# A change to a kernel

A Trainium2 kernel in Tile. Each change is traced through the code before it is run; then its result is given, and at the end why.

## The inputs

The reference program's inputs, by name, type and shape:

~~~text
x: float32 [128, 128, 256]
adj: float32 [128, 128, 128]
L0_gnn_w_se: float32 [3, 256]
L0_gnn_b_se: float32 [3]
L0_gnn_conv1_w: float32 [256, 256, 1]
L0_gnn_bn1_g: float32 [256]
L0_gnn_bn1_b: float32 [256]
L0_gnn_bn1_m: float32 [256]
L0_gnn_bn1_v: float32 [256]
L0_gnn_conv2_w: float32 [256, 256, 17]
L0_gnn_bn2_g: float32 [256]
L0_gnn_bn2_b: float32 [256]
L0_gnn_bn2_m: float32 [256]
L0_gnn_bn2_v: float32 [256]
L0_gnn_w_msg: float32 [256, 256]
L0_gnn_b_msg: float32 [256]
L0_gnn_w_ih: float32 [768, 512]
L0_gnn_b_ih: float32 [768]
L0_gnn_w_hh: float32 [768, 256]
L0_gnn_b_hh: float32 [768]
L1_gnn_W1: float32 [5, 256, 512]
L1_gnn_b1: float32 [5, 512]
L1_gnn_W2: float32 [5, 512, 256]
L1_gnn_b2: float32 [5, 256]
L1_gnn_fusion_w: float32 [5]
~~~

## The kernel

This version passes the check below. Parts that the changes do not touch are left out, as marked.

~~~python
from contextlib import ExitStack
import numpy as np
import concourse.bass as bass
import concourse.tile as tile
from concourse import mybir
from concourse._compat import with_exitstack
FP = mybir.dt.float32
AF = mybir.ActivationFunctionType
ALU = mybir.AluOpType
PSUM = bass.MemoryType.PSUM
DRAM = bass.MemoryType.DRAM
B, N, D = 128, 128, 256
TAPS, PAD = 17, 8
HID = 512
EPS = 1e-5
P = 128
GB = 4
NQ = B // GB
F = 48
OB = F - TAPS + 1
NB = N // OB
BG = P // NB
BQ = BG // GB
NBAT = B // BG
NF = F // 2 - 1
NSLOT = 72
HB = NB // 2 * F
SB = 16
QS = SB // GB
NBLK = B // SB
GROUPS = [list(range(25)), list(range(9)), [0, 9, 10, 11, 12, 13, 14],
          [6, 7, 8, 12, 13, 14], [3, 4, 5, 9, 10, 11]]
NG = len(GROUPS)
SIZES = [len(g) for g in GROUPS]
OFFS = [sum(SIZES[:i]) for i in range(NG)]
NR = sum(SIZES)
NN = 25
RP = 64
WIDE = 32
def _runs():
    out = []
    for g, nodes in enumerate(GROUPS):
        i = 0
        while i < len(nodes):
            j = i
            while j + 1 < len(nodes) and nodes[j + 1] == nodes[j] + 1:
                j += 1
            out.append((OFFS[g] + i, nodes[i], j - i + 1))
            i = j + 1
    return out
# ... lines 51 to 53 left out
    tap = np.zeros((TAPS, NSLOT))
# ... lines 55 to 82 left out
    fwd, inv, tap = _fourier()
# ... lines 84 to 103 left out
        for role, factors in roles.items():
# ... lines 105 to 120 left out
    at, o = {}, 0
    for name, a in parts.items():
        at[name] = (o, o + a.shape[1])
        o += a.shape[1]
    return np.concatenate(list(parts.values()), 1).astype(np.float32), at
CONSTS, CAT = _constants()
VECS = [("bn1_g", 2), ("bn1_b", 2), ("bn1_m", 2), ("bn1_v", 2), ("bn2_g", 2), ("bn2_b", 2),
# ... lines 128 to 132 left out
NVEC = _o
class Lane:
    def __init__(self, programs, ahead=1, weight=1.0):
        self.waiting, self.ahead, self.weight = list(programs), ahead, weight
        self.running = []
        self.done = 0.0
    def fill(self, now):
        while self.waiting and len(self.running) < self.ahead:
            self.running.append([self.waiting.pop(0), now])
        return bool(self.running)
    def first(self):
        return min(self.running, key=lambda r: r[1])
class Order:
    def __init__(self):
        self.now = 0.0
    def run(self, *lanes, until=None):
        for lane in lanes:
            lane.done = 0.0
        while True:
            live = [lane for lane in lanes if lane.fill(self.now)]
            if not live or (until is not None and until not in live):
                return
            live.sort(key=lambda lane: lane.done / lane.weight)
            picks = [(lane, lane.first()) for lane in live]
            lane, r = next((p for p in picks if p[1][1] <= self.now),
                           min(picks, key=lambda p: p[1][1]))
            self.now = max(self.now, r[1])
            step = next(r[0], None)
            if step is None:
                lane.running.remove(r)
                continue
            self.now += step[0]
            lane.done += step[0]
            r[1] = self.now + step[1]
@with_exitstack
def kernel_body(ctx: ExitStack, tc: tile.TileContext, x, adj, consts, vecs, w_se, conv1_w,
# ... lines 169 to 171 left out
    dr = ctx.enter_context(tc.tile_pool(name="dr", bufs=1, space=DRAM))
    cp = ctx.enter_context(tc.tile_pool(name="cp", bufs=1))
    wp = ctx.enter_context(tc.tile_pool(name="wp", bufs=1))
    f2 = ctx.enter_context(tc.tile_pool(name="f2", bufs=2))
    pacc = ctx.enter_context(tc.tile_pool(name="pacc", bufs=4, space=PSUM))
    ptmp = ctx.enter_context(tc.tile_pool(name="ptmp", bufs=4, space=PSUM))
    hTd = [dr.tile([P, 2, 512], FP, name=f"hTd{q}") for q in range(NQ)]
    wfd = dr.tile([NSLOT, D, D], FP, name="wfd")
    yd = [dr.tile([P, F, D], FP, name=f"yd{b}") for b in range(NBAT)]
    x1d = [dr.tile([SB, WIDE, D], FP, name=f"x1d{b}") for b in range(NBLK)]
    cst = cp.tile([P, CONSTS.shape[1]], FP, name="cst")
    nc.scalar.dma_start(out=cst, in_=consts)
    vec = cp.tile([P, NVEC], FP, name="vec")
    nc.scalar.dma_start(out=vec, in_=vecs)
    def c(name):
        a, b = CAT[name]
        return cst[:, a:b]
    def v(name, i=None):
        a, b = VAT[name]
        return vec[:, a:b] if i is None else vec[:, a + i:a + i + 1]
    ident = c("ident")
    fwd, inv = c("fwd"), c("inv")
    def weight(pool, src, shape, pattern, name, eng, **kw):
        t = pool.tile(shape, FP, name=name)
        eng.dma_start(out=t, in_=src.rearrange(pattern, p=P, **kw))
        return t
    c1w = weight(wp, conv1_w, [P, 2, D], "(k p) o -> p k o", "c1w", nc.scalar)
    wse = weight(wp, w_se, [P, 2, 67], "(k p) o -> p k o", "wse", nc.scalar)
    wmsg = weight(wp, w_msg, [P, 2, D], "(k p) o -> p k o", "wmsg", nc.scalar)
    bmsg = cp.tile([P, D], FP, name="bmsg")
    nc.scalar.dma_start(out=bmsg, in_=b_msg.partition_broadcast(P))
    scl, sft = {}, {}
    for bn in ("bn1", "bn2"):
        s = cp.tile([P, 2], FP, name=f"s_{bn}")
        nc.vector.tensor_scalar(s, v(bn + "_v"), EPS, None, op0=ALU.add)
        nc.gpsimd.tensor_tensor(s, s, c("mhalf")[:, :2], ALU.pow)
        nc.vector.tensor_mul(s, s, v(bn + "_g"))
        t = cp.tile([P, 2], FP, name=f"t_{bn}")
        nc.vector.tensor_mul(t, v(bn + "_m"), s)
        nc.vector.tensor_sub(t, v(bn + "_b"), t)
        scl[bn], sft[bn] = s, t
    brz = cp.tile([P, 4], FP, name="brz")
    nc.vector.tensor_add(brz, v("b_ih")[:, 0:4], v("b_hh")[:, 0:4])
    prow = ptmp.tile([P, 4, P], FP, tag="tmp", name="prow")
    for i, a in enumerate((scl["bn1"][:, 0:1], scl["bn1"][:, 1:2], sft["bn1"][:, 0:1],
                           sft["bn1"][:, 1:2])):
        wide = f2.tile([P, P], FP, tag="wide", name=f"wide{i}")
        nc.vector.tensor_copy(wide, a.to_broadcast([P, P]))
        nc.tensor.matmul(prow[:, i], wide, ident, start=True, stop=True)
    brow = cp.tile([P, D], FP, name="brow")
    nc.vector.tensor_copy(brow, prow[:, 2:4].rearrange("p a c -> p (a c)"))
    for k in range(2):
        nc.vector.tensor_mul(c1w[:, k], c1w[:, k], prow[:, 0:2].rearrange("p a c -> p (a c)"))
    wse9 = wp.tile([P, 2, WIDE], FP, name="wse9")
    nc.vector.memset(wse9, 0.0)
    for role in range(3):
        nc.vector.tensor_copy(wse9[:, :, 3 * role:3 * role + 3], wse[:, :, :3])
    pbs = ptmp.tile([P, 512], FP, tag="tmp", name="pbs")
    nc.tensor.matmul(pbs[:, :1], c("sel"), v("b_se"), start=True, stop=True)
    bse = cp.tile([P, 1], FP, name="bse")
    nc.vector.tensor_copy(bse, pbs[:, :1])
    emb = c("emb")
    embb = cp.tile([P, 4], FP, name="embb")
    nc.vector.scalar_tensor_tensor(embb, emb[:, 4:8], bse, emb[:, 8:12],
                                   op0=ALU.mult, op1=ALU.add)
    def layernorm(dst, src, tag):
        st = f2.tile([P, 4, 6], FP, tag=tag + "st", name="st")
        mv = f2.tile([P, 4, 2], FP, tag=tag + "mv", name="mv")
        rs = f2.tile([P, 4], FP, tag=tag + "rs", name="rs")
        for t in range(4):
            nc.vector.bn_stats(st[:, t], src[:, t])
            nc.vector.bn_aggr(mv[:, t], st[:, t])
        nc.vector.tensor_scalar(rs, mv[:, :, 1], EPS, None, op0=ALU.add)
        nc.gpsimd.tensor_tensor(rs, rs, c("mhalf")[:, :4], ALU.pow)
        for t in range(4):
            nc.vector.tensor_scalar(dst[:, t], src[:, t], mv[:, t, 0:1], rs[:, t:t + 1],
                                    op0=ALU.subtract, op1=ALU.mult)
    lab = ExitStack()
    ab = lab.enter_context(tc.tile_pool(name="ab", bufs=2, side="right"))
    xf = lab.enter_context(tc.tile_pool(name="xf", bufs=1, side="right"))
    X = xf.tile([P, 2, F, P], FP, name="X")
    XA, LOADED, A_DONE, B_DONE, G_DONE, C_DONE = {}, set(), set(), set(), {-1}, set()
    def load_x(t, q):
        for j in range(GB):
            nc.sync.dma_start(out=t[j * WIDE:(j + 1) * WIDE],
                              in_=x[q * GB + j].rearrange("(t n) c -> n t c", n=WIDE))
    def load_xa(q):
        LOADED.add(q)
        XA[q] = ab.tile([P, 4, D], FP, tag="xa", name=f"xa{q}", bufs=3)
        load_x(XA[q], q)
    def stage_a(q):
        while q // BQ and q // BQ - 1 not in B_DONE:
            yield 0.0, 1.0
        for n in (q, q + 1):
            if n not in LOADED and n < NQ and n // BQ == q // BQ:
                load_xa(n)
        yield 0.0, 3.0 if q % BQ == 0 else 0.0
        xn = XA.pop(q)
        layernorm(xn, xn, "a")
        yield 0.0, 8.0
        hT = ab.tile([P, 2, 512], FP, tag="hTa", name=f"hTa{q}")
        for cc in range(2):
            ph = ptmp.tile([P, 4, GB, WIDE], FP, tag="tmp", name=f"ph{q}_{cc}")
            for t in range(4):
                nc.tensor.transpose(ph[:, t].rearrange("p j n -> p (j n)"),
                                    xn[:, t, cc * P:(cc + 1) * P], ident)
            nc.scalar.activation(
                hT[:, cc].rearrange("p (j t n) -> p t j n", j=GB, t=4), ph, AF.Relu)
        yield 0.9, 2.5
        nc.gpsimd.dma_start(out=hTd[q], in_=hT)
        h1 = ab.tile([P, GB, D], FP, tag="h1", name=f"h1{q}")
        for h in range(2):
            pc = ptmp.tile([P, 2, D], FP, tag="tmp", name=f"pc{q}_{h}")
            for i in range(2):
                for k in range(2):
                    nc.tensor.matmul(pc[:, i], hT[:, k, (2 * h + i) * N:(2 * h + i + 1) * N],
                                     c1w[:, k], start=(k == 0), stop=(k == 1))
            s = slice(2 * h, 2 * h + 2)
            nc.vector.tensor_tensor(h1[:, s], pc, brow[:, None, :].to_broadcast([P, 2, D]),
                                    ALU.add)
            nc.gpsimd.tensor_scalar(h1[:, s], h1[:, s], 0.0, None, op0=ALU.max)
            yield 1.75, 2.5 * h
        for h in range(2):
            for k in range(2):
                pf = ptmp.tile([P, 2, D], FP, tag="tmp", name=f"pf{q}_{k}_{h}")
                for i in range(2):
                    nc.tensor.matmul(pf[:, i, :F * NB], h1[:, 2 * h + i, k * P:(k + 1) * P],
                                     fwd, start=True, stop=True)
                g0 = (q % BQ * GB + 2 * h) * NB
                dst = X[:, k, :, g0:g0 + 2 * NB].rearrange("p f (g b) -> p f g b", b=NB)
                src = pf[:, :, :F * NB].rearrange("p g (f b) -> p f g b", b=NB)
                if k == 0:
                    nc.vector.tensor_copy(dst, src)
                else:
                    nc.scalar.activation(dst, src, AF.Copy)
            yield 1.3, 0.0
        A_DONE.add(q)
    def load_taps(tw):
        wts = []
        for n in range(4):
            wt = tw.tile([P, 16, D], FP, tag="wt", name=f"wt{n}", bufs=4)
            src = conv2_w.rearrange("(r n i) t o -> n t r i o", r=4, n=4)[n]
            for r in range(4):
                nc.sync.dma_start(out=wt[32 * r:32 * r + 16], in_=src[:16, r])
            nc.sync.dma_start(out=wt[16::32], in_=src[16])
            wts.append(wt)
        return wts
    def tap_weights(tw, wts):
        for n in range(4):
            for m in range(8):
                st = tw.tile([NSLOT, 4, 512], FP, tag="ws", name=f"ws{n}_{m}")
                for r in range(4):
                    pw = pacc.tile([P, 512], FP, tag="acc", name=f"pw{n}_{m}_{r}")
                    rows = slice(32 * r, 32 * r + TAPS)
                    nc.tensor.matmul(
                        pw[:NSLOT], c("tap")[rows],
                        wts[n][rows, 2 * m:2 * m + 2].rearrange("t i o -> t (i o)"),
                        start=True, stop=True)
                    if r == 3:
                        nc.vector.tensor_copy(st[:, r], pw[:NSLOT])
                    else:
                        nc.scalar.activation(st[:, r], pw[:NSLOT], AF.Copy)
                i0 = 16 * n + 2 * m
                nc.gpsimd.dma_start(
                    out=wfd.rearrange("s (r i) o -> s r i o", r=4)[:, :, i0:i0 + 2],
                    in_=st.rearrange("s r (i o) -> s r i o", i=2))
                yield 0.9, 1.2
    def stage_b(bat):
        while not all(q in A_DONE for q in range(bat * BQ, (bat + 1) * BQ)):
            yield 0.0, 0.5
        WF = {}
        def load_w(f):
            w = WF[f] = xf.tile([P, 2, 3, D], FP, tag="wf", name=f"wf{bat}_{f}", bufs=3)
            a, n = (0, 2) if f == 0 else (3 * f - 1, 3)
            for k in range(2):
                nc.sync.dma_start(out=w[:, k, :n],
                                  in_=wfd[a:a + n, k * P:(k + 1) * P].rearrange("s p o -> p s o"))
        XS = {}
        def add_x(f):
            XS[f] = xf.tile([P, 2, P], FP, tag="xs", name=f"xs{bat}_{f}", bufs=3)
            nc.gpsimd.tensor_tensor(XS[f], X[:, :, 2 * f], X[:, :, 2 * f + 1], ALU.add)
        for f in range(2):
            load_w(f)
        add_x(1)
        yield 0.0, 2.0
        late = None
        for f in range(NF + 1):
            if f + 2 <= NF:
                load_w(f + 2)
                add_x(f + 2)
            w = WF.pop(f)
            y = xf.tile([P, 2, D], FP, tag="y", name=f"y{bat}_{f}", bufs=3)
            if f == 0:
                pa = pacc.tile([P, 2, D], FP, tag="acc", name=f"pa{bat}_{f}")
                for s in range(2):
                    for k in range(2):
                        nc.tensor.matmul(pa[:, s], X[:, k, s], w[:, k, s],
                                         start=(k == 0), stop=(k == 1))
                nc.vector.tensor_copy(y, pa)
            else:
                pa = pacc.tile([P, D], FP, tag="acc", name=f"pa{bat}_{f}")
                pb = pacc.tile([P, 2, D], FP, tag="acc", name=f"pb{bat}_{f}")
                xs = XS.pop(f)
                for k in range(2):
                    nc.tensor.matmul(pa, xs[:, k], w[:, k, 0], start=(k == 0), stop=(k == 1))
                for s, part in ((0, 1), (1, 0)):
                    for k in range(2):
                        nc.tensor.matmul(pb[:, s], X[:, k, 2 * f + part], w[:, k, 1 + s],
                                         start=(k == 0), stop=(k == 1))
                pac = f2.tile([P, D], FP, tag="pac", name=f"pac{bat}_{f}")
                nc.scalar.activation(pac, pa, AF.Copy)
                nc.vector.tensor_tensor(y, pac[:, None, :].to_broadcast([P, 2, D]), pb, ALU.add)
            if late is not None:
                nc.gpsimd.dma_start(out=yd[bat][:, 2 * f - 2:2 * f], in_=late)
            late = y
            yield 1.7 if f == 0 else 2.6, 1.0
        nc.gpsimd.dma_start(out=yd[bat][:, F - 2:F], in_=late)
        B_DONE.add(bat)
    IN, X1 = {}, {}
    def load_c(q):
        hT = io.tile([P, 2, 512], FP, tag="hT", name=f"hT{q}")
        nc.sync.dma_start(out=hT, in_=hTd[q])
        ad = io.tile([P, GB, N], FP, tag="adj", name=f"adj{q}")
        nc.sync.dma_start(out=ad, in_=adj[q * GB:(q + 1) * GB].rearrange("b n m -> n b m"))
        IN[q] = [hT, ad]
    def load_c2(q):
        yt = io.tile([HB, 2 * GB, D], FP, tag="yt", name=f"yt{q}")
        x0 = q % BQ * 2 * GB
        nc.sync.dma_start(
            out=yt, in_=yd[q // BQ].rearrange("(x b) f c -> (b f) x c", b=NB // 2)
            [:, x0:x0 + 2 * GB])
        xt = io.tile([P, 4, D], FP, tag="xt", name=f"xt{q}")
        load_x(xt, q)
        IN[q] += [yt, xt]
    def stage_c(q):
        while q - 1 not in G_DONE:
            yield 0.0, 0.5
        if q == 0:
            load_c(0)
            yield 0.0, 4.0
        hT, ad = IN[q][:2]
        if q + 1 < NQ:
            load_c(q + 1)
        pse = ptmp.tile([P, 512], FP, tag="tmp", name=f"pse{q}")
# ... lines 416 to 419 left out
        ef = fr.tile([P, 4, N], FP, tag="r", name=f"ef{q}")
# ... lines 421 to 427 left out
        lr = fr.tile([P, 2, N], FP, tag="lr", name=f"lr{q}")
        nc.gpsimd.tensor_tensor(lr, ef[:, 0::2], ef[:, 1::2], ALU.mult)
        yield 0.5, 0.0
        msgs = []
        for h in range(2):
            pm = ptmp.tile([P, 2, D], FP, tag="tmp", name=f"pm{q}_{h}")
# ... lines 434 to 438 left out
            msg = fr.tile([P, 2, D], FP, tag=f"msg{h}", name=f"msg{q}_{h}")
# ... lines 440 to 443 left out
        pds = [(ptmp, pacc)[i % 2].tile([P, N], FP, tag=("tmp", "acc")[i % 2], name=f"pd{q}_{i}")
               for i in range(GB)]
        pt = ptmp.tile([P, GB, N], FP, tag="tmp", name=f"pt{q}")
        aT = fr.tile([P, GB, N], FP, tag="z", name=f"aT{q}")
# ... lines 448 to 456 left out
        xm = fr.tile([P, 2, 512], FP, tag="xnmp", name=f"xnmp{q}")
        for h in range(2):
            px = ptmp.tile([P, 2, 2, N], FP, tag="tmp", name=f"px{q}_{h}")
# ... lines 460 to 466 left out
        while q // BQ not in B_DONE:
# ... lines 468 to 471 left out
        yt, xt = IN.pop(q)[2:]
        xc = fr.tile([P, 2, 512], FP, tag="xc", name=f"xc{q}")
        for co in range(2):
            pc = pacc.tile([P, 512], FP, tag="acc", name=f"pi{q}_{co}")
# ... lines 476 to 478 left out
            nc.vector.scalar_tensor_tensor(xc[:, co], pc, scl["bn2"][:, co:co + 1], hT[:, co],
                                           op0=ALU.mult, op1=ALU.add)
# ... lines 481 to 485 left out
        go = fr.tile([P, 2, 512], FP, tag="go", name=f"go{q}")
        def gate(ps, col, ih, hh):
            ops = []
            if hh:
                ops += [(whh[:, k, col:col + P], hT[:, k]) for k in range(2)]
            if ih:
                ops += [(wih[:, i, col:col + P], a) for i, a in xin]
            for i, (w, a) in enumerate(ops):
                nc.tensor.matmul(ps, w, a, start=(i == 0), stop=(i == len(ops) - 1))
        for dc in range(2):
            pr = pacc.tile([P, 512], FP, tag="acc", name=f"pr{q}_{dc}")
            gate(pr, dc * P, True, True)
            r = fr.tile([P, 512], FP, tag="r", name=f"r{q}_{dc}")
            nc.scalar.activation(r, pr, AF.Sigmoid, bias=brz[:, dc:dc + 1])
            yield 5.2, 0.0
            ph = pacc.tile([P, 512], FP, tag="acc", name=f"pg{q}_{dc}")
            gate(ph, 2 * D + dc * P, False, True)
            nc.vector.scalar_tensor_tensor(r, ph, v("b_hh", 4 + dc), r, op0=ALU.add, op1=ALU.mult)
            yield 1.75, 0.0
            pn = pacc.tile([P, 512], FP, tag="acc", name=f"pn{q}_{dc}")
# ... lines 506 to 509 left out
            pz = pacc.tile([P, 512], FP, tag="acc", name=f"pz{q}_{dc}")
            gate(pz, D + dc * P, True, True)
            z = fr.tile([P, 512], FP, tag="z", name=f"z{q}_{dc}")
            nc.scalar.activation(z, pz, AF.Sigmoid, bias=brz[:, 2 + dc:3 + dc])
            d = fr.tile([P, 512], FP, tag="d", name=f"d{q}_{dc}")
# ... lines 515 to 523 left out
        for h in range(2):
            po = ptmp.tile([P, 2, D], FP, tag="tmp", name=f"po{q}_{h}")
# ... lines 526 to 544 left out
    S, B1_DONE, P_DONE, Y_DONE = {}, set(), set(), set()
    def setup_1():
        while NBAT - 1 not in B_DONE:
            yield 0.0, 1.0
        lab.close()
        pool = S["pool"] = ctx.enter_context(
            tc.tile_pool(name="l1", bufs=1, side="right", reuse_waits="tile"))
        S["pool2"] = ctx.enter_context(
            tc.tile_pool(name="l2", bufs=2, side="right", reuse_waits="tile"))
        b2s = pool.tile([NG, D], FP, name="b2s")
        nc.sync.dma_start(out=b2s, in_=b2)
        fus = pool.tile([P, NG], FP, name="fus")
        nc.sync.dma_start(out=fus, in_=fusion_w.partition_broadcast(P))
        S["w1"] = weight(pool, W1, [P, 5, 2, HID], "g (k p) o -> p g k o", "w1", nc.sync)
        S["w2"] = weight(pool, W2, [P, 5, 4, D], "g (k p) o -> p g k o", "w2", nc.sync)
        at2 = S["at2"] = [pool.tile([P, SB // 2, 2, RP], FP, name=f"at2{i}") for i in range(2)]
        r4 = S["r4"] = [pool.tile([P, QS, GB, NR], FP, name=f"r4{i}") for i in range(2)]
        S["yz"] = pool.tile([P, 2, SB, RP], FP, name="yz")
        S["b1"] = pool.tile([NN, SB, RP], FP, name="b1")
        for t in (*at2, *r4, S["yz"], S["b1"]):
            nc.gpsimd.memset(t, 0.0)
        yield 0.0, 12.0
        fmx = pool.tile([P, 1], FP, name="fmx")
        nc.vector.reduce_max(fmx, fus, axis=mybir.AxisListType.X)
        nc.vector.tensor_scalar(fus, fus, fmx, None, op0=ALU.subtract)
        nc.scalar.activation(fus, fus, AF.Exp)
        fsm = pool.tile([P, 1], FP, name="fsm")
        nc.vector.reduce_sum(fsm, fus, axis=mybir.AxisListType.X)
        nc.vector.reciprocal(fsm, fsm)
        nc.vector.tensor_scalar(fus, fus, fsm, None, op0=ALU.mult)
        nc.vector.tensor_mul(fus, fus, c("grp"))
        wrow = pool.tile([P, 1], FP, name="wrow")
        nc.vector.reduce_sum(wrow, fus, axis=mybir.AxisListType.X)
        s2w = S["s2w"] = pool.tile([P, 2 * WIDE], FP, name="s2w")
        nc.vector.tensor_scalar(s2w, c("s2"), wrow, None, op0=ALU.mult)
        b2row = S["b2row"] = pool.tile([P, D], FP, name="b2row")
        pb2 = ptmp.tile([P, 512], FP, tag="tmp", name="pb2")
        nc.tensor.matmul(pb2[:, :D], c("grpt")[:NG], b2s, start=True, stop=True)
        nc.vector.tensor_copy(b2row, pb2[:, :D])
        last = NBLK - 1
        X1[last] = S["pool2"].tile([P, QS, D], FP, tag="x1l", name=f"x1_{last}", bufs=1)
        P_DONE.add(-1)
        B1_DONE.add(-1)
        Y_DONE.add(-1)
        yield 0.5, 0.0
    def rows_of_x(blk, wait=True):
        ready = all(q in C_DONE for q in range(blk * QS, (blk + 1) * QS))
        if blk in S or not (wait or ready and blk - 1 in Y_DONE):
            return
        while not (all(q in C_DONE for q in range(blk * QS, (blk + 1) * QS))
                   and blk - 1 in Y_DONE):
            yield 0.0, 0.5
        if blk not in X1:
# ... lines 598 to 600 left out
        x1h = S[blk] = pool2.tile([P, QS, D], FP, tag="x1h", name=f"x1h{blk}", bufs=1)
        layernorm(x1h, X1[blk], "b")
        nc.gpsimd.tensor_scalar(x1h, x1h, 0.0, None, op0=ALU.max)
        yield 0.0, 8.0 if wait else 0.0
    def load_x1(blk):
        X1[blk] = S["pool2"].tile([P, QS, D], FP, tag="x1", name=f"x1_{blk}")
        for j in range(GB):
            nc.sync.dma_start(out=X1[blk][j * WIDE:(j + 1) * WIDE],
                              in_=x1d[blk].rearrange("(q j) n c -> j n q c", j=GB)[j])
    def prepare(blk):
# ... lines 611 to 614 left out
        aj = pool2.tile([NN, SB, NN], FP, tag="aj", name=f"aj{blk}")
        nc.sync.dma_start(out=aj, in_=adj[blk * SB:(blk + 1) * SB, :NN, :NN]
                          .rearrange("b n m -> n b m"))
        if blk not in X1 and all(q in C_DONE for q in range(blk * QS, (blk + 1) * QS)):
# ... lines 619 to 624 left out
        dg = pool2.tile([NN, SB, NG], FP, tag="dg", name=f"dg{blk}")
# ... lines 626 to 629 left out
        pa = ptmp.tile([P, SB // 2, RP], FP, tag="tmp", name=f"pa{blk}")
# ... lines 631 to 633 left out
        ac = pool.tile([P, SB // 2, RP], FP, tag="ac", name=f"ac{blk}")
        nc.vector.tensor_mul(ac, pa, c("same")[:, None, :].to_broadcast([P, SB // 2, RP]))
        pdg = ptmp.tile([P, SB // 2, 2, NG], FP, tag="tmp", name=f"pdg{blk}")
        nc.tensor.matmul(pdg.rearrange("p a s g -> p (a s g)"), c("et")[:NN],
                         dg.rearrange("n b g -> n (b g)"), start=True, stop=True)
        dsel = pool.tile([P, SB // 2, 2 * NG], FP, tag="dsel", name=f"dsel{blk}")
        nc.vector.tensor_mul(dsel, pdg.rearrange("p a s g -> p a (s g)"),
                             c("sgrp")[:, None, :].to_broadcast([P, SB // 2, 2 * NG]))
        dm = pool.tile([P, SB // 2], FP, tag="dm", name=f"dm{blk}")
        zo = pool.tile([P, SB // 2], FP, tag="zo", name=f"zo{blk}")
# ... lines 644 to 646 left out
        nc.gpsimd.tensor_tensor(dm, dm, c("mhalf"), ALU.pow)
        nc.gpsimd.tensor_mul(zo, zo, dm)
        nc.gpsimd.tensor_sub(dm, dm, zo)
        yield 2.0, 3.0
        yield from rows_of_x(blk, wait=False)
        dd = pool.tile([P, SB // 2, RP], FP, tag="dd", name=f"dd{blk}")
        nc.vector.tensor_mul(dd, c("diag")[:, None, :].to_broadcast([P, SB // 2, RP]),
# ... lines 654 to 656 left out
        pg = ptmp.tile([P, SB // 2, RP], FP, tag="tmp", name=f"pg{blk}")
# ... lines 658 to 662 left out
        pr4 = ptmp.tile([P, QS, 2, RP], FP, tag="tmp", name=f"pr4{blk}")
# ... lines 664 to 671 left out
    def block(blk):
        while not (blk in P_DONE and blk - 1 in B1_DONE):
# ... lines 674 to 677 left out
        for q in range(QS):
            py = ptmp.tile([P, 2, GB, NR], FP, tag="tmp", name=f"py{blk}_{q}")
# ... lines 680 to 686 left out
        hs = {}
        def first(g):
            n, o = SIZES[g], OFFS[g]
            hh = hs[g] = pool.tile([P, 4, SB, n], FP, tag="hh", name=f"hh{blk}_{g}", bufs=2)
            for m in range(4):
                ph = pacc.tile([P, SB, n], FP, tag="acc", name=f"ph1{blk}_{g}_{m}")
                for k in range(2):
                    nc.tensor.matmul(ph, w1[:, g, k, m * P:(m + 1) * P],
                                     yz[:, k, :, o:o + n], start=(k == 0), stop=(k == 1))
                nc.scalar.activation(hh[:, m], ph, AF.Relu, bias=v("b1", g * 4 + m))
        def second(g):
            n, o = SIZES[g], OFFS[g]
            for cc in range(2):
                pz = pacc.tile([P, SB, n], FP, tag="acc", name=f"pz1{blk}_{g}_{cc}")
                for m in range(4):
                    nc.tensor.matmul(pz, w2[:, g, m, cc * P:(cc + 1) * P], hs[g][:, m],
                                     start=(m == 0), stop=(m == 3))
                nc.vector.tensor_copy(yz[:, cc, :, o:o + n], pz)
# ... lines 705 to 711 left out
        zts = {}
        def turn(q):
            pz = ptmp.tile([P, 2, D], FP, tag="tmp", name=f"pzt{blk}_{q}")
            for a in range(2):
                for cc in range(2):
                    b0 = q * GB + 2 * a
                    nc.tensor.transpose(
                        pz[:, a, cc * P:(cc + 1) * P],
                        yz[:, cc, b0:b0 + 2, :].rearrange("p s r -> p (s r)"), ident)
            zt = zts[q] = pool.tile([P, 2, D], FP, tag="zt", name=f"zt{blk}_{q}", bufs=4)
            nc.scalar.activation(zt, pz, AF.Copy)
        def gather(q):
            zt = zts[q]
            pg2 = ptmp.tile([P, 2, D], FP, tag="tmp", name=f"pg2{blk}_{q}")
            for a in range(2):
                nc.tensor.matmul(pg2[:, a], at2[:, 2 * q + a].rearrange("p s r -> p (s r)"),
                                 zt[:, a], start=True, stop=True)
            nc.vector.tensor_tensor(zt, pg2, b2row[:, None, :].to_broadcast([P, 2, D]), ALU.add)
            nc.scalar.activation(zt, zt, AF.Relu)
        def fuse(q):
            zt = zts.pop(q)
            pf = ptmp.tile([P, D], FP, tag="tmp", name=f"pfu{blk}_{q}")
            for a in range(2):
                nc.tensor.matmul(pf[a * 2 * WIDE:(a + 1) * 2 * WIDE], s2w, zt[:, a],
                                 start=True, stop=True)
            nc.vector.tensor_add(x1[:, q], x1[:, q], pf)
        for q in range(QS):
            turn(q)
            yield 0.45, 0.2
        for q in range(QS):
            gather(q)
            yield 0.9, 0.2
        B1_DONE.add(blk)
        for q in range(QS):
            fuse(q)
            yield 0.5, 0.0 if q < QS - 1 else 1.0
# ... lines 748 to 751 left out
    order = Order()
    with tc.tile_pool(name="tw", bufs=2) as tw:
        load_xa(0)
        load_xa(1)
        taps = load_taps(tw)
        order.run(Lane([stage_a(q) for q in range(BQ)], ahead=2), Lane([tap_weights(tw, taps)]))
    wg = ctx.enter_context(tc.tile_pool(name="wg", bufs=1, reuse_waits="tile"))
    io = ctx.enter_context(tc.tile_pool(name="io", bufs=2, reuse_waits="tile"))
    fr = ctx.enter_context(tc.tile_pool(name="fr", bufs=1, reuse_waits="tile"))
    wih = weight(wg, w_ih, [P, 4, 3 * D], "(k p) o -> p k o", "wih", nc.scalar)
    whh = weight(wg, w_hh, [P, 2, 3 * D], "(k p) o -> p k o", "whh", nc.scalar)
    first, second = [stage_b(0)], [setup_1()]
    for bat in range(1, NBAT):
        first += [stage_a(q) for q in range(bat * BQ, (bat + 1) * BQ)] + [stage_b(bat)]
    for blk in range(NBLK):
        second += [prepare(blk), block(blk)]
    groups = Lane([stage_c(q) for q in range(NQ)], ahead=2)
    side = Lane(first, ahead=2, weight=0.5)
    order.run(groups, side, until=side)
    order.run(groups, Lane(second, ahead=2, weight=0.4))
def _columns(a):
    return a.reshape(-1, P).T
def kernel(**inputs):
    import concourse.bacc as _bacc
    from concourse.bass_utils import run_bass_kernel_spmd as _run
    i0 = {k[len("L0_gnn_"):]: np.asarray(a) for k, a in inputs.items() if k.startswith("L0_gnn_")}
    i1 = {k[len("L1_gnn_"):]: np.asarray(a) for k, a in inputs.items() if k.startswith("L1_gnn_")}
    w_se = np.zeros((D, 67), np.float32)
    vecs = np.zeros((P, NVEC), np.float32)
    for n, _ in VECS:
        a, b = VAT[n]
        if n == "b_se":
            for k in (0, 32, 64):
                vecs[k:k + 3, a] = i0[n]
                w_se[:, k:k + 3] = i0["w_se"].T
        else:
            vecs[:, a:b] = _columns((i0[n] if n in i0 else i1[n]).reshape(-1))
    arrays = {
        "x": np.asarray(inputs["x"]), "adj": np.asarray(inputs["adj"]), "consts": CONSTS,
        "vecs": vecs, "w_se": w_se, "conv1_w": i0["conv1_w"][:, :, 0].T,
        "conv2_w": i0["conv2_w"].transpose(1, 2, 0), "w_msg": i0["w_msg"].T, "b_msg": i0["b_msg"],
# ... lines 793 to 797 left out
    args = [nc.dram_tensor(k, a.shape, mybir.dt.from_np(a.dtype), kind="ExternalInput").ap()
            for k, a in arrays.items()]
    args.append(nc.dram_tensor("out", (B, N, D), FP, kind="ExternalOutput").ap())
# ... lines 801 to 805 left out
~~~

## The check

Each version is built for the chip and then run in the instruction-level simulator with its race detector on. The run must end, and the outputs must be finite and agree with the reference within bounds. A version can fail by a data race, a semaphore race, a deadlock, NaN or inf, wrong values, a read of memory that it has not written, or a refusal by the build. The simulator fills memory that was never written with NaN and refuses most reads of bytes that still belong to an earlier tile. Tile gives a tile its slot at its first write; tiles of one tag take their slots in the order in which the code first writes them, while other ready work may be reordered; a deadlock over slots is found when the kernel is built.

## Change 1, to the kernel above

~~~diff
--- before.py
+++ after.py
@@ -24,6 +24,8 @@
 NBAT = B // BG
 NF = F // 2 - 1
 NSLOT = 72
+NPART = 8
+CQ, CR = D // 4, D // 16
 HB = NB // 2 * F
 SB = 16
 QS = SB // GB
@@ -157,8 +159,10 @@
             lane, r = next((p for p in picks if p[1][1] <= self.now),
                            min(picks, key=lambda p: p[1][1]))
             self.now = max(self.now, r[1])
+            nm = r[0].__name__ + str({k: v for k, v in (r[0].gi_frame.f_locals if r[0].gi_frame else {}).items() if k in ('q','blk','bat')})
             step = next(r[0], None)
             if step is None:
+                print('END', round(self.now,1), nm)
                 lane.running.remove(r)
                 continue
             self.now += step[0]
@@ -172,11 +176,14 @@
     dr = ctx.enter_context(tc.tile_pool(name="dr", bufs=1, space=DRAM))
     cp = ctx.enter_context(tc.tile_pool(name="cp", bufs=1))
     wp = ctx.enter_context(tc.tile_pool(name="wp", bufs=1))
+    io = ctx.enter_context(tc.tile_pool(name="io", bufs=2))
+    fr = ctx.enter_context(tc.tile_pool(name="fr", bufs=1))
     f2 = ctx.enter_context(tc.tile_pool(name="f2", bufs=2))
     pacc = ctx.enter_context(tc.tile_pool(name="pacc", bufs=4, space=PSUM))
     ptmp = ctx.enter_context(tc.tile_pool(name="ptmp", bufs=4, space=PSUM))
     hTd = [dr.tile([P, 2, 512], FP, name=f"hTd{q}") for q in range(NQ)]
-    wfd = dr.tile([NSLOT, D, D], FP, name="wfd")
+    wfd = dr.tile([P, NPART, NSLOT, CQ], FP, name="wfd")
+    xmd = [dr.tile([P, 2, 512], FP, name=f"xmd{q}") for q in range(BQ)]
     yd = [dr.tile([P, F, D], FP, name=f"yd{b}") for b in range(NBAT)]
     x1d = [dr.tile([SB, WIDE, D], FP, name=f"x1d{b}") for b in range(NBLK)]
     cst = cp.tile([P, CONSTS.shape[1]], FP, name="cst")
@@ -196,44 +203,16 @@
         eng.dma_start(out=t, in_=src.rearrange(pattern, p=P, **kw))
         return t
     c1w = weight(wp, conv1_w, [P, 2, D], "(k p) o -> p k o", "c1w", nc.scalar)
-    wse = weight(wp, w_se, [P, 2, 67], "(k p) o -> p k o", "wse", nc.scalar)
+    wse = weight(wp, w_se, [P, 2, 3], "(k p) o -> p k o", "wse", nc.scalar)
     wmsg = weight(wp, w_msg, [P, 2, D], "(k p) o -> p k o", "wmsg", nc.scalar)
     bmsg = cp.tile([P, D], FP, name="bmsg")
     nc.scalar.dma_start(out=bmsg, in_=b_msg.partition_broadcast(P))
     scl, sft = {}, {}
-    for bn in ("bn1", "bn2"):
-        s = cp.tile([P, 2], FP, name=f"s_{bn}")
-        nc.vector.tensor_scalar(s, v(bn + "_v"), EPS, None, op0=ALU.add)
-        nc.gpsimd.tensor_tensor(s, s, c("mhalf")[:, :2], ALU.pow)
-        nc.vector.tensor_mul(s, s, v(bn + "_g"))
-        t = cp.tile([P, 2], FP, name=f"t_{bn}")
-        nc.vector.tensor_mul(t, v(bn + "_m"), s)
-        nc.vector.tensor_sub(t, v(bn + "_b"), t)
-        scl[bn], sft[bn] = s, t
     brz = cp.tile([P, 4], FP, name="brz")
-    nc.vector.tensor_add(brz, v("b_ih")[:, 0:4], v("b_hh")[:, 0:4])
-    prow = ptmp.tile([P, 4, P], FP, tag="tmp", name="prow")
-    for i, a in enumerate((scl["bn1"][:, 0:1], scl["bn1"][:, 1:2], sft["bn1"][:, 0:1],
-                           sft["bn1"][:, 1:2])):
-        wide = f2.tile([P, P], FP, tag="wide", name=f"wide{i}")
-        nc.vector.tensor_copy(wide, a.to_broadcast([P, P]))
-        nc.tensor.matmul(prow[:, i], wide, ident, start=True, stop=True)
     brow = cp.tile([P, D], FP, name="brow")
-    nc.vector.tensor_copy(brow, prow[:, 2:4].rearrange("p a c -> p (a c)"))
-    for k in range(2):
-        nc.vector.tensor_mul(c1w[:, k], c1w[:, k], prow[:, 0:2].rearrange("p a c -> p (a c)"))
     wse9 = wp.tile([P, 2, WIDE], FP, name="wse9")
-    nc.vector.memset(wse9, 0.0)
-    for role in range(3):
-        nc.vector.tensor_copy(wse9[:, :, 3 * role:3 * role + 3], wse[:, :, :3])
-    pbs = ptmp.tile([P, 512], FP, tag="tmp", name="pbs")
-    nc.tensor.matmul(pbs[:, :1], c("sel"), v("b_se"), start=True, stop=True)
-    bse = cp.tile([P, 1], FP, name="bse")
-    nc.vector.tensor_copy(bse, pbs[:, :1])
+    embb = cp.tile([P, 4], FP, name="embb")
     emb = c("emb")
-    embb = cp.tile([P, 4], FP, name="embb")
-    nc.vector.scalar_tensor_tensor(embb, emb[:, 4:8], bse, emb[:, 8:12],
-                                   op0=ALU.mult, op1=ALU.add)
     def layernorm(dst, src, tag):
         st = f2.tile([P, 4, 6], FP, tag=tag + "st", name="st")
         mv = f2.tile([P, 4, 2], FP, tag=tag + "mv", name="mv")
@@ -246,9 +225,40 @@
         for t in range(4):
             nc.vector.tensor_scalar(dst[:, t], src[:, t], mv[:, t, 0:1], rs[:, t:t + 1],
                                     op0=ALU.subtract, op1=ALU.mult)
+    def fold():
+        for bn in ("bn1", "bn2"):
+            s = cp.tile([P, 2], FP, name=f"s_{bn}")
+            nc.vector.tensor_scalar(s, v(bn + "_v"), EPS, None, op0=ALU.add)
+            nc.gpsimd.tensor_tensor(s, s, c("mhalf")[:, :2], ALU.pow)
+            nc.vector.tensor_mul(s, s, v(bn + "_g"))
+            t = cp.tile([P, 2], FP, name=f"t_{bn}")
+            nc.vector.tensor_mul(t, v(bn + "_m"), s)
+            nc.vector.tensor_sub(t, v(bn + "_b"), t)
+            scl[bn], sft[bn] = s, t
+        nc.vector.tensor_add(brz, v("b_ih")[:, 0:4], v("b_hh")[:, 0:4])
+        prow = ptmp.tile([P, 4, P], FP, tag="tmp", name="prow")
+        for i, a in enumerate((scl["bn1"][:, 0:1], scl["bn1"][:, 1:2], sft["bn1"][:, 0:1],
+                               sft["bn1"][:, 1:2])):
+            wide = f2.tile([P, P], FP, tag="wide", name=f"wide{i}")
+            nc.vector.tensor_copy(wide, a.to_broadcast([P, P]))
+            nc.tensor.matmul(prow[:, i], wide, ident, start=True, stop=True)
+        nc.vector.tensor_copy(brow, prow[:, 2:4].rearrange("p a c -> p (a c)"))
+        for k in range(2):
+            nc.vector.tensor_mul(c1w[:, k], c1w[:, k], prow[:, 0:2].rearrange("p a c -> p (a c)"))
+        nc.vector.memset(wse9, 0.0)
+        for role in range(3):
+            nc.vector.tensor_copy(wse9[:, :, 3 * role:3 * role + 3], wse[:, :, :3])
+        pbs = ptmp.tile([P, 512], FP, tag="tmp", name="pbs")
+        nc.tensor.matmul(pbs[:, :1], c("sel"), v("b_se"), start=True, stop=True)
+        bse = cp.tile([P, 1], FP, name="bse")
+        nc.vector.tensor_copy(bse, pbs[:, :1])
+        nc.vector.scalar_tensor_tensor(embb, emb[:, 4:8], bse, emb[:, 8:12],
+                                       op0=ALU.mult, op1=ALU.add)
+        yield 1.5, 0.0
     lab = ExitStack()
     ab = lab.enter_context(tc.tile_pool(name="ab", bufs=2, side="right"))
     xf = lab.enter_context(tc.tile_pool(name="xf", bufs=1, side="right"))
+    LATE = {}
     X = xf.tile([P, 2, F, P], FP, name="X")
     XA, LOADED, A_DONE, B_DONE, G_DONE, C_DONE = {}, set(), set(), set(), {-1}, set()
     def load_x(t, q):
@@ -306,50 +316,66 @@
                     nc.scalar.activation(dst, src, AF.Copy)
             yield 1.3, 0.0
         A_DONE.add(q)
-    def load_taps(tw):
+    def tap_weights():
+        mid = ExitStack()
+        tw = mid.enter_context(tc.tile_pool(name="tw", bufs=2))
         wts = []
-        for n in range(4):
-            wt = tw.tile([P, 16, D], FP, tag="wt", name=f"wt{n}", bufs=4)
-            src = conv2_w.rearrange("(r n i) t o -> n t r i o", r=4, n=4)[n]
+        def load(n):
+            wt = tw.tile([P, CR, P], FP, tag="wt", name=f"wt{n}", bufs=3)
             for r in range(4):
-                nc.sync.dma_start(out=wt[32 * r:32 * r + 16], in_=src[:16, r])
-            nc.sync.dma_start(out=wt[16::32], in_=src[16])
+                nc.sync.dma_start(out=wt[32 * r:32 * r + 16], in_=conv2_w[n, r, :16])
+            nc.sync.dma_start(out=wt[16::32], in_=conv2_w[n, :, 16])
             wts.append(wt)
-        return wts
-    def tap_weights(tw, wts):
-        for n in range(4):
-            for m in range(8):
-                st = tw.tile([NSLOT, 4, 512], FP, tag="ws", name=f"ws{n}_{m}")
+        for n in range(3):
+            load(n)
+        yield 0.0, 4.0
+        for n in range(NPART):
+            ws = tw.tile([P, NSLOT, CQ], FP, tag="ws", name=f"ws{n}")
+            for c0, c1 in ((0, 6), (6, 11), (11, 16)):
+                pws = [pacc.tile([P, c1 - c0, NSLOT], FP, tag="acc", name=f"pw{n}_{c0}_{r}")
+                       for r in range(4)]
+                for i in range(c0, c1):
+                    for r in range(4):
+                        rows = slice(32 * r, 32 * r + TAPS)
+                        nc.tensor.matmul(pws[r][:, i - c0], wts[n][rows, i], c("tap")[rows],
+                                         start=True, stop=True)
                 for r in range(4):
-                    pw = pacc.tile([P, 512], FP, tag="acc", name=f"pw{n}_{m}_{r}")
-                    rows = slice(32 * r, 32 * r + TAPS)
-                    nc.tensor.matmul(
-                        pw[:NSLOT], c("tap")[rows],
-                        wts[n][rows, 2 * m:2 * m + 2].rearrange("t i o -> t (i o)"),
-                        start=True, stop=True)
-                    if r == 3:
-                        nc.vector.tensor_copy(st[:, r], pw[:NSLOT])
+                    dst = ws[:, :, r * CR + c0:r * CR + c1].rearrange("p s c -> p c s")
+                    if r == 1:
+                        nc.vector.tensor_copy(dst, pws[r])
                     else:
-                        nc.scalar.activation(st[:, r], pw[:NSLOT], AF.Copy)
-                i0 = 16 * n + 2 * m
-                nc.gpsimd.dma_start(
-                    out=wfd.rearrange("s (r i) o -> s r i o", r=4)[:, :, i0:i0 + 2],
-                    in_=st.rearrange("s r (i o) -> s r i o", i=2))
-                yield 0.9, 1.2
+                        nc.scalar.activation(dst, pws[r], AF.Copy)
+                yield 1.3, 1.5
+            nc.gpsimd.dma_start(out=wfd[:, n], in_=ws)
+            if n + 3 < NPART:
+                load(n + 3)
+        mid.close()
+        wg = ctx.enter_context(tc.tile_pool(name="wg", bufs=1, reuse_waits="tile"))
+        LATE["wih"] = weight(wg, w_ih, [P, 4, 3 * D], "(k p) o -> p k o", "wih", nc.sync)
+        LATE["whh"] = weight(wg, w_hh, [P, 2, 3 * D], "(k p) o -> p k o", "whh", nc.sync)
+        LATE["io"] = ctx.enter_context(tc.tile_pool(name="io2", bufs=2, reuse_waits="tile"))
+        LATE["xf"] = lab.enter_context(
+            tc.tile_pool(name="xw", bufs=3, side="right", reuse_waits="tile"))
     def stage_b(bat):
         while not all(q in A_DONE for q in range(bat * BQ, (bat + 1) * BQ)):
             yield 0.0, 0.5
-        WF = {}
+        while "xf" not in LATE:
+            yield 0.0, 0.5
+        if bat == 0:
+            yield 0.0, 12.0
+        WF, xf = {}, LATE["xf"]
         def load_w(f):
-            w = WF[f] = xf.tile([P, 2, 3, D], FP, tag="wf", name=f"wf{bat}_{f}", bufs=3)
+            w = WF[f] = xf.tile([P, NPART, 3, CQ], FP, tag="wf", name=f"wf{bat}_{f}")
             a, n = (0, 2) if f == 0 else (3 * f - 1, 3)
-            for k in range(2):
-                nc.sync.dma_start(out=w[:, k, :n],
-                                  in_=wfd[a:a + n, k * P:(k + 1) * P].rearrange("s p o -> p s o"))
+            nc.sync.dma_start(out=w[:, :, :n], in_=wfd[:, :, a:a + n])
         XS = {}
         def add_x(f):
-            XS[f] = xf.tile([P, 2, P], FP, tag="xs", name=f"xs{bat}_{f}", bufs=3)
+            XS[f] = xf.tile([P, 2, P], FP, tag="xs", name=f"xs{bat}_{f}")
             nc.gpsimd.tensor_tensor(XS[f], X[:, :, 2 * f], X[:, :, 2 * f + 1], ALU.add)
+        def product(ps, xk, f, s):
+            for k in range(2):
+                nc.tensor.matmul(ps.rearrange("p (o c) -> p o c", c=CQ), xk(k),
+                                 WF[f][:, 4 * k:4 * k + 4, s], start=(k == 0), stop=(k == 1))
         for f in range(2):
             load_w(f)
         add_x(1)
@@ -359,25 +385,19 @@
             if f + 2 <= NF:
                 load_w(f + 2)
                 add_x(f + 2)
-            w = WF.pop(f)
-            y = xf.tile([P, 2, D], FP, tag="y", name=f"y{bat}_{f}", bufs=3)
+            y = xf.tile([P, 2, D], FP, tag="y", name=f"y{bat}_{f}")
             if f == 0:
                 pa = pacc.tile([P, 2, D], FP, tag="acc", name=f"pa{bat}_{f}")
                 for s in range(2):
-                    for k in range(2):
-                        nc.tensor.matmul(pa[:, s], X[:, k, s], w[:, k, s],
-                                         start=(k == 0), stop=(k == 1))
+                    product(pa[:, s], lambda k: X[:, k, s], f, s)
                 nc.vector.tensor_copy(y, pa)
             else:
                 pa = pacc.tile([P, D], FP, tag="acc", name=f"pa{bat}_{f}")
                 pb = pacc.tile([P, 2, D], FP, tag="acc", name=f"pb{bat}_{f}")
                 xs = XS.pop(f)
-                for k in range(2):
-                    nc.tensor.matmul(pa, xs[:, k], w[:, k, 0], start=(k == 0), stop=(k == 1))
+                product(pa, lambda k: xs[:, k], f, 0)
                 for s, part in ((0, 1), (1, 0)):
-                    for k in range(2):
-                        nc.tensor.matmul(pb[:, s], X[:, k, 2 * f + part], w[:, k, 1 + s],
-                                         start=(k == 0), stop=(k == 1))
+                    product(pb[:, s], lambda k: X[:, k, 2 * f + part], f, 1 + s)
                 pac = f2.tile([P, D], FP, tag="pac", name=f"pac{bat}_{f}")
                 nc.scalar.activation(pac, pa, AF.Copy)
                 nc.vector.tensor_tensor(y, pac[:, None, :].to_broadcast([P, 2, D]), pb, ALU.add)
@@ -387,31 +407,27 @@
             yield 1.7 if f == 0 else 2.6, 1.0
         nc.gpsimd.dma_start(out=yd[bat][:, F - 2:F], in_=late)
         B_DONE.add(bat)
-    IN, X1 = {}, {}
+    IN, X1, N_DONE = {}, {}, set()
     def load_c(q):
         hT = io.tile([P, 2, 512], FP, tag="hT", name=f"hT{q}")
         nc.sync.dma_start(out=hT, in_=hTd[q])
-        ad = io.tile([P, GB, N], FP, tag="adj", name=f"adj{q}")
-        nc.sync.dma_start(out=ad, in_=adj[q * GB:(q + 1) * GB].rearrange("b n m -> n b m"))
+        if q in N_DONE:
+            ad = fr.tile([P, 2, 512], FP, tag="xnmp", name=f"xms{q}")
+            nc.sync.dma_start(out=ad, in_=xmd[q])
+        else:
+            ad = io.tile([P, GB, N], FP, tag="adj", name=f"adj{q}")
+            nc.sync.dma_start(out=ad, in_=adj[q * GB:(q + 1) * GB].rearrange("b n m -> n b m"))
         IN[q] = [hT, ad]
     def load_c2(q):
-        yt = io.tile([HB, 2 * GB, D], FP, tag="yt", name=f"yt{q}")
+        yt = LATE["io"].tile([HB, 2 * GB, D], FP, tag="yt", name=f"yt{q}")
         x0 = q % BQ * 2 * GB
         nc.sync.dma_start(
             out=yt, in_=yd[q // BQ].rearrange("(x b) f c -> (b f) x c", b=NB // 2)
             [:, x0:x0 + 2 * GB])
-        xt = io.tile([P, 4, D], FP, tag="xt", name=f"xt{q}")
+        xt = LATE["io"].tile([P, 4, D], FP, tag="xt", name=f"xt{q}")
         load_x(xt, q)
         IN[q] += [yt, xt]
-    def stage_c(q):
-        while q - 1 not in G_DONE:
-            yield 0.0, 0.5
-        if q == 0:
-            load_c(0)
-            yield 0.0, 4.0
-        hT, ad = IN[q][:2]
-        if q + 1 < NQ:
-            load_c(q + 1)
+    def neighbours(q, hT, ad, xm):
         pse = ptmp.tile([P, 512], FP, tag="tmp", name=f"pse{q}")
         for k in range(2):
             for j in range(GB):
@@ -426,7 +442,7 @@
                 nc.scalar.activation(ef[:, i], pse[:, :N], AF.Identity, scale=emb[:, i:i + 1],
                                      bias=embb[:, i:i + 1])
         lr = fr.tile([P, 2, N], FP, tag="lr", name=f"lr{q}")
-        nc.gpsimd.tensor_tensor(lr, ef[:, 0::2], ef[:, 1::2], ALU.mult)
+        nc.vector.tensor_tensor(lr, ef[:, 0::2], ef[:, 1::2], ALU.mult)
         yield 0.5, 0.0
         msgs = []
         for h in range(2):
@@ -454,7 +470,6 @@
             nc.scalar.activation(aT[:, j], pds[j], AF.Exp)
         nc.vector.tensor_mul(aT, aT, pt)
         yield 0.9, 3.0
-        xm = fr.tile([P, 2, 512], FP, tag="xnmp", name=f"xnmp{q}")
         for h in range(2):
             px = ptmp.tile([P, 2, 2, N], FP, tag="tmp", name=f"px{q}_{h}")
             for i in range(2):
@@ -464,6 +479,36 @@
             nc.vector.tensor_copy(xm[:, :, h * 256:(h + 1) * 256],
                                   px.rearrange("p d i n -> p d (i n)"))
             yield 0.9, 0.0
+    def early(q):
+        while q not in A_DONE:
+            yield 0.0, 0.5
+        if q == 0:
+            load_c(0)
+            yield 0.0, 6.0
+        hT, ad = IN.pop(q)
+        if q + 1 < BQ and q + 1 in A_DONE:
+            load_c(q + 1)
+        xm = fr.tile([P, 2, 512], FP, tag="xnmp", name=f"xnmp{q}")
+        yield from neighbours(q, hT, ad, xm)
+        nc.gpsimd.dma_start(out=xmd[q], in_=xm)
+        if q + 1 < BQ and q + 1 not in IN:
+            while q + 1 not in A_DONE:
+                yield 0.0, 0.5
+            load_c(q + 1)
+            yield 0.0, 6.0
+        N_DONE.add(q)
+    def stage_c(q):
+        while q - 1 not in G_DONE:
+            yield 0.0, 0.5
+        if q == 0:
+            load_c(0)
+            yield 0.0, 4.0
+        hT, xm = IN[q][:2]
+        if q + 1 < NQ:
+            load_c(q + 1)
+        if q >= BQ:
+            ad, xm = xm, fr.tile([P, 2, 512], FP, tag="xnmp", name=f"xnmp{q}")
+            yield from neighbours(q, hT, ad, xm)
         while q // BQ not in B_DONE:
             yield 0.0, 1.0
         if len(IN[q]) == 2:
@@ -483,6 +528,7 @@
         if q + 1 < NQ and (q + 1) // BQ in B_DONE:
             load_c2(q + 1)
         xin = [(2, xm[:, 0]), (3, xm[:, 1]), (0, xc[:, 0]), (1, xc[:, 1])]
+        wih, whh = LATE["wih"], LATE["whh"]
         go = fr.tile([P, 2, 512], FP, tag="go", name=f"go{q}")
         def gate(ps, col, ih, hh):
             ops = []
@@ -750,17 +796,10 @@
                 out=out[blk * SB:(blk + 1) * SB, :WIDE].rearrange("(q j) n c -> j n q c", j=GB)[j],
                 in_=x1[j * WIDE:(j + 1) * WIDE])
     order = Order()
-    with tc.tile_pool(name="tw", bufs=2) as tw:
-        load_xa(0)
-        load_xa(1)
-        taps = load_taps(tw)
-        order.run(Lane([stage_a(q) for q in range(BQ)], ahead=2), Lane([tap_weights(tw, taps)]))
-    wg = ctx.enter_context(tc.tile_pool(name="wg", bufs=1, reuse_waits="tile"))
-    io = ctx.enter_context(tc.tile_pool(name="io", bufs=2, reuse_waits="tile"))
-    fr = ctx.enter_context(tc.tile_pool(name="fr", bufs=1, reuse_waits="tile"))
-    wih = weight(wg, w_ih, [P, 4, 3 * D], "(k p) o -> p k o", "wih", nc.scalar)
-    whh = weight(wg, w_hh, [P, 2, 3 * D], "(k p) o -> p k o", "whh", nc.scalar)
-    first, second = [stage_b(0)], [setup_1()]
+    load_xa(0)
+    order.run(Lane([stage_a(q) for q in range(BQ)] + [stage_b(0)], ahead=2),
+              Lane([fold(), tap_weights()] + [early(q) for q in range(BQ)]))
+    first, second = [], [setup_1()]
     for bat in range(1, NBAT):
         first += [stage_a(q) for q in range(bat * BQ, (bat + 1) * BQ)] + [stage_b(bat)]
     for blk in range(NBLK):
@@ -776,20 +815,18 @@
     from concourse.bass_utils import run_bass_kernel_spmd as _run
     i0 = {k[len("L0_gnn_"):]: np.asarray(a) for k, a in inputs.items() if k.startswith("L0_gnn_")}
     i1 = {k[len("L1_gnn_"):]: np.asarray(a) for k, a in inputs.items() if k.startswith("L1_gnn_")}
-    w_se = np.zeros((D, 67), np.float32)
     vecs = np.zeros((P, NVEC), np.float32)
     for n, _ in VECS:
         a, b = VAT[n]
         if n == "b_se":
-            for k in (0, 32, 64):
-                vecs[k:k + 3, a] = i0[n]
-                w_se[:, k:k + 3] = i0["w_se"].T
+            vecs[:3, a] = i0[n]
         else:
             vecs[:, a:b] = _columns((i0[n] if n in i0 else i1[n]).reshape(-1))
     arrays = {
         "x": np.asarray(inputs["x"]), "adj": np.asarray(inputs["adj"]), "consts": CONSTS,
-        "vecs": vecs, "w_se": w_se, "conv1_w": i0["conv1_w"][:, :, 0].T,
-        "conv2_w": i0["conv2_w"].transpose(1, 2, 0), "w_msg": i0["w_msg"].T, "b_msg": i0["b_msg"],
+        "vecs": vecs, "w_se": i0["w_se"].T, "conv1_w": i0["conv1_w"][:, :, 0].T,
+        "conv2_w": i0["conv2_w"].reshape(4, 4, CR, 2, P, TAPS).transpose(3, 0, 1, 5, 2, 4)
+        .reshape(NPART, 4, TAPS, CR, P), "w_msg": i0["w_msg"].T, "b_msg": i0["b_msg"],
         "w_ih": i0["w_ih"].T, "w_hh": i0["w_hh"].T, "W1": i1["W1"], "W2": i1["W2"],
         "b2": i1["b2"], "fusion_w": i1["fusion_w"],
     }
~~~

### Trace

1. The hunks, in diff order.
 - Constants: `NPART=8`, `CQ=64`, `CR=16`.
 - `Order.run`: builds `nm` and prints it when a generator ends.
 - Pools: `io`, `fr` open at the start; `wfd` becomes [128,8,72,64]; new DRAM tiles `xmd`.
 - Setup: `wse` shrinks to [P,2,3]; the folding of bn, `brow`, `wse9`, `embb` moves into generator `fold`.
 - `tap_weights`: new layout, `tw` opened inside, tags `wt` (3), `ws` (2), four `acc` banks per group; then `wg`, `io2`, `xw` open.
 - `stage_b`: `wf`, `xs`, `y` from `xw`; matmuls through `product`.
 - `load_c`: may load `xmd` into tag `xnmp`; `load_c2` uses `io2`.
 - `neighbours` split out, `lr` moved to vector; new `early`; `stage_c` takes a stored `xm`.
 - Driver lanes; host arrays `w_se`, `b_se`, `conv2_w`.

2. Does `nm` break the run? It is computed before `next`, with `gi_frame` tested for None; an ended generator is removed. It only prints.

3. Is `fold` traced before its results are read? The run begins at now=0. The first lane runs `stage_a(0)`: `yield 0.0, 3.0`. Then `stage_a(1)` yields (0,0), pops xa1, runs `layernorm`, and sleeps 8. Layernorm reads only `xn` and `mhalf`. The next eligible entry at time 0 is `fold`, which emits everything in one step before `yield 1.5, 0.0`. The first reader of `c1w` and `brow` is a later step of `stage_a`, after time 3. `embb`, `wse9` and `scl` are read later still. The order holds.

4. Pool nesting and space. Left stack: cp, wp, io, fr, f2, then tw; `mid.close()` removes the top, then wg and io2 go on. Right stack: ab, xf, xw, all in `lab`. Both are last-in first-out.
 tw: wt 16*128*4 = 8 KiB x 3, ws 72*64*4 = 18 KiB x 2, so 60 KiB. After the close: wg 18 KiB, io2 (8+4)*2 = 24 KiB, xw (6+1+2)*3 = 27 KiB, so 69 KiB. The later phase is the larger of the two. It holds the same tiles as the passing version (wf is still 8*3*64*4 = 6 KiB) with a smaller `wse`. No growth there.
 Could wg or xw take bytes tw still uses? Each opens with `reuse_waits="tile"`, and Tile tracks accesses; whether the wait also covers a reuse from the other side is the builder's, and no printed line shows it failing.

5. Tap layout. Host: output channel is (4,4,16), input (2,128); `transpose(3,0,1,5,2,4)` gives (2,4,4,17,16,128), reshaped to [8,4,17,16,128], so n = 4*k + o_hi. `conv2_w[n, r, :16]` is [16,16,128] into `wt[32r:32r+16]`; `conv2_w[n, :, 16]` is [4,16,128] into partitions 16,48,80,112. Each matmul has lhsT [17,128] and rhs [17,72], output [128,72]. Columns per tile: 6*72 = 432 fp32 = 1728 bytes, inside one 2 KiB bank. Groups 6, 5, 5 cover 16 channels.
 Row tiles 0, 32, 64, 96 write concurrently: same bank? The Trainium skill, on PSUM, says different row tiles may not share a bank at once. `pws` is four separate tiles and two live tiles do not share a bank; the next group waits for the copies. Each column set has one start/stop matmul, so clearing the bits over the bank loses no sum.

6. Tap reads. `ws[:, :, r*16+c]` holds channel r*16+c of o_hi, so `wfd[p, 4k+o_hi, slot, :]` is complete over r. `product` multiplies by `WF[f][:, 4k:4k+4, s]`, [128,4,64], into `ps` viewed as (4,64): channel o_hi*64 + r*16 + c, matching the host split. Slots: f=0 reads 0..1, f=1 reads 2..4, f=23 reads 68..70, all below 72. The s values 0, 1, 2 agree with the old `w[:, k, s]`. The lambdas are called at once, so no late binding.

7. wt recycling: n=0..2 preloaded; after n=0 `load(3)` reuses slot 0, whose matmuls precede in code; the last load is n=7 at n=4. ws alternates two slots, released by the `wfd` DMA. Four `acc` tiles fill pacc, first written r=0..3 in allocation order; the copies free them within the same step, with no foreign tile in between.

8. Does `stage_b(0)` start safely? It waits for all A_DONE and for `"xf" in LATE`, set at the end of `tap_weights`. The lane of `fold, tap_weights` does not depend on `stage_b`, so the polling ends. All `wfd` writes are traced before the first `load_w`; Tile orders the DRAM access. `xf` is local to `stage_b`, assigned before its nested functions use it; X is still the outer tile.

9. `early`. q=0: `load_c(0)` takes the adj branch, since N_DONE is empty. `IN.pop(0)`, load 1 if A_DONE, compute, write `xmd[0]`. If 1 was not loaded, it waits and loads it before returning, so `early(1)` finds IN[1]. q=7: no next load, `xmd[7]`, N_DONE = 0..7. IN is then empty, so `stage_c(0)` loads afresh, all through the N_DONE branch. The write to `xmd` precedes its read in code and is tracked.

10. Tag `xnmp` has one slot. `stage_c(0)` writes xms0, then `load_c(1)` writes xms1 while xms0 is still to be read by `gate`. Deadlock? xms1's DMA needs xms0's release, which needs the gate matmuls. These need hT0, xc0 and the weights, from tags `hT` (two slots), `xc`, `yt`, none behind xms1 in its own tag. The sync DMAs of yt0 and xt0 follow xms1 in code, but other ready work may be reordered past the blocked one. `stage_c(1)`'s reads come after. At q=7 `load_c(8)` takes adj, so the next xnmp writer is `neighbours(8)`, after xms7's reads in code. No cycle; only the prefetch is lost.

11. `lr` on vector: two SBUF inputs with the same start partition; legal. `stage_c(8)`: `ad, xm = xm, fr.tile(...)` keeps adj in `ad`; right.

12. Host `b_se`: only rows 0..2 are filled, formerly 0..2, 32..34 and 64..66. The product is `c("sel")` against `v("b_se")`; `sel` is in unprinted `_constants`. If it picked rows 32 or 64 the bias would be lost. The printed `wse[:, :, :3]` uses only the first copy of the weights, which shows the padded copies idle there; sel cannot be decided. Likewise the unprinted readers of `wse9` in `neighbours`.

13. Later batches: `first` is batches 1 to 3, `stage_a(8)` finds B_DONE={0}; `LATE["xf"]` stays open until `lab.close()` in `setup_1`, after batch 3. `wih, whh` are bound before `gate` is called.

14. Weighing: no printed line fails. The riskiest new access is the single-slot `xnmp` prefetch in `load_c`, closed by slots being granted per tag in code order while the yt and xt loads of `load_c2` have their own tags. Residual doubt sits in `sel` and in xw overlying tw. A pass is expected.

Verdict before the run: it passes the check (chance of passing: 73 in 100).

### Result

The version deadlocked.

~~~text
DeadlockException: Deadlock detected!
Tile xms1_2525 (needed by I-2526, InstDMACopy from kernel.py::416) is waiting for a slot of tag 'xnmp' of pool 'fr' (bufs=1); all of that tag's slots are held by xms0_2472.
If the tiles on a line above must be live at the same time, raise bufs= for their tag or give some of them another tag.
  line 838, in kernel: with tile.TileContext(nc) as tc:
~~~

## Trying a fix

The message says that `xms1`, first written by a DMA, waits for the only slot of tag `xnmp` in pool `fr`, which `xms0` holds. After `early(7)`, `N_DONE` holds 0 to 7, so `stage_c(0)` calls `load_c(0)`, then `load_c(1)`: `xms1` is written before `gate` has read `xms0`. Those reads need `xc0`, hence `yt0`, which `load_c2(0)` issues later on the same `nc.sync`. Step 10 let them pass the blocked DMA; the deadlock suggests that they did not. The line setting it off is the `xnmp` tile in `load_c`. The repair here places each write after the earlier tile's reads. A second buffer would cost 4 KiB per partition with unprinted headroom, so `stage_c` takes the load. Other printed rings permit their prefetches.

~~~diff
--- before.py
+++ after.py
@@ -413,6 +413,5 @@
         nc.sync.dma_start(out=hT, in_=hTd[q])
         if q in N_DONE:
-            ad = fr.tile([P, 2, 512], FP, tag="xnmp", name=f"xms{q}")
-            nc.sync.dma_start(out=ad, in_=xmd[q])
+            ad = None
         else:
             ad = io.tile([P, GB, N], FP, tag="adj", name=f"adj{q}")
@@ -504,9 +503,12 @@
             load_c(0)
             yield 0.0, 4.0
-        hT, xm = IN[q][:2]
+        hT, ad = IN[q][:2]
+        if q < BQ:
+            xm = fr.tile([P, 2, 512], FP, tag="xnmp", name=f"xms{q}")
+            nc.sync.dma_start(out=xm, in_=xmd[q])
         if q + 1 < NQ:
             load_c(q + 1)
         if q >= BQ:
-            ad, xm = xm, fr.tile([P, 2, 512], FP, tag="xnmp", name=f"xnmp{q}")
+            xm = fr.tile([P, 2, 512], FP, tag="xnmp", name=f"xnmp{q}")
             yield from neighbours(q, hT, ad, xm)
         while q // BQ not in B_DONE:
~~~

`stage_c(q)` starts only after `q - 1` is in `G_DONE`, likely added after that group's gates. Each `xms` write then follows the previous tile's reads, so the one slot turns over. `hT` and later `adj` loads stay early, `IN[q]` keeps two entries for `load_c2`, and no tag grows. Stored `xmd` results are still used. Risks are the unprinted place of that addition, `sel`, the space total and another deadlock hidden behind this one. Chance of passing: 75 in 100.

The patched version passed the check.

The build no longer stops on `xnmp`, and the patched version passes; it was not run on a chip. The patch cures the fault and gives up only the early loads of `xmd`: for groups 1 to 7 the load came one group ahead, and for group 0 it came before `yield 0.0, 4.0`. "`xc0`, hence `yt0`" guesses at left-out lines, as does the place of the `G_DONE` addition. The message names the slot and its holder, but not what kept `xms0` from its release; that the `yt0` and `xt0` loads stayed behind `xms1` is inferred. A second slot is another place to mend, if its space is found.

## Why change 1 failed

Tiles of one tag that are live together need as many slots, and a slot is given in the order of the first writes: this is the check's own rule and the message's advice. Before the change `xnmp` also had one slot, but `stage_c(q)` wrote it itself, after `while q - 1 not in G_DONE`. What `load_c` prefetched was `hT` and `adj`, each in `io` with two slots.

On a chip. The build stops while the instructions are being ordered, so no program exists and nothing reaches a chip.

The trace in hindsight. Step 10 went wrong. It found the overlap exactly ("`load_c(1)` writes xms1 while xms0 is still to be read by `gate`"), then closed it with "other ready work may be reordered past the blocked one". That permission was taken as a promise that the `yt` and `xt` loads overtake a copy stuck for a slot on the same `nc.sync`. Nothing printed grants that.

A live count would have shown the risk: for q from 0 to 6, from `load_c(q + 1)` to the last `gate` of group q, two `xnmp` tiles are live against `bufs=1`. The neighbouring prefetch tag `hT`, used in the same way, has two slots. The patched version ends that overlap by keeping the one slot and moving the write.

"No cycle; only the prefetch is lost" is therefore false, and so is step 14's closing of this access by separate tags for `yt` and `xt`. Separate tags do not free the slot that `xms1` awaits. The doubt about `sel` did not decide the case. The sums of step 4 (60 and 69 KiB) and the slots of step 6 recount correctly.

To carry over. When a change turns a tile computed in place into one prefetched for the next group, count the tiles of its tag that are live between that prefetch and the current group's last read, and compare with `bufs`. Do not count on later loads from the same issuing engine overtaking the load that waits for the slot.
